# A change to a kernel

A Trainium2 kernel in Tile. Each change is traced through the code before it is run; then its result is given, and at the end why.

## The inputs

From the reference program:

~~~python
kernel_name = 'mk_xattn_ffn_d2_seqx_r8_9b742b'
~~~

The reference program's inputs, by name, type and shape:

~~~text
x: float32 [128, 64, 128]
ctx_1024: float32 [128, 64, 128]
mask_SxS2_ik0: int32 [64, 64]
mask_Bx1x1xS2_if1: int32 [128, 1, 1, 64]
L0_xattn_Wq: float32 [128, 128]
L0_xattn_bq: float32 [128]
L0_xattn_Wk: float32 [128, 128]
L0_xattn_bk: float32 [128]
L0_xattn_Wv: float32 [128, 128]
L0_xattn_bv: float32 [128]
L0_xattn_Wo: float32 [128, 128]
L0_xattn_bo: float32 [128]
L0_ffn_Wr: float32 [8, 128]
L0_ffn_Wqkv: float32 [8, 128, 384]
L0_ffn_Wo: float32 [8, 128, 128]
L1_xattn_sa_wq: float32 [128, 128]
L1_xattn_sa_bq: float32 [128]
L1_xattn_sa_wk: float32 [128, 128]
L1_xattn_sa_bk: float32 [128]
L1_xattn_sa_wv: float32 [128, 128]
L1_xattn_sa_bv: float32 [128]
L1_xattn_sa_wo: float32 [128, 128]
L1_xattn_sa_bo: float32 [128]
L1_xattn_ca_wq: float32 [128, 128]
L1_xattn_ca_bq: float32 [128]
L1_xattn_ca_wk: float32 [128, 128]
L1_xattn_ca_bk: float32 [128]
L1_xattn_ca_wv: float32 [128, 128]
L1_xattn_ca_bv: float32 [128]
L1_xattn_ca_wo: float32 [128, 128]
L1_xattn_ca_bo: float32 [128]
L1_xattn_ff_w1: float32 [128, 512]
L1_xattn_ff_b1: float32 [512]
L1_xattn_ff_w2: float32 [512, 128]
L1_xattn_ff_b2: float32 [128]
L1_xattn_g1: float32 [128]
L1_xattn_b1: float32 [128]
L1_xattn_g2: float32 [128]
L1_xattn_b2: float32 [128]
L1_xattn_g3: float32 [128]
L1_xattn_b3: float32 [128]
L1_ffn_router_w: float32 [16, 128]
L1_ffn_bias: float32 [16]
L1_ffn_gate_w: float32 [16, 128, 128]
L1_ffn_up_w: float32 [16, 128, 128]
L1_ffn_down_w: float32 [16, 128, 128]
L1_ffn_sh_gate_w: float32 [128, 256]
L1_ffn_sh_up_w: float32 [128, 256]
L1_ffn_sh_down_w: float32 [256, 128]
~~~

## The kernel

This version passes the check below. Parts that the changes do not touch are left out, as marked.

~~~python
import math
from contextlib import ExitStack, contextmanager
import numpy as np
import concourse.bass as bass
import concourse.tile as tile
from concourse import mybir
from concourse.masks import make_identity
from concourse._compat import with_exitstack
F32 = mybir.dt.float32
I32 = mybir.dt.int32
AF = mybir.ActivationFunctionType
ALU = mybir.AluOpType
AX = mybir.AxisListType
PSUM = bass.MemoryType.PSUM
DRAM = bass.MemoryType.DRAM
P = 128
S = 64
NB = 8
CH = NB * S
T = CH // P
NH = 16
HD = P // NH
NP = NH // 2
NR = 4
E0 = 8
KT = 8
ROT = 64
E1 = 16
NG, TKG, TOPK = 4, 2, 4
EPG = E1 // NG
NEG = -1.0e30
HUGE = 3.0e38
VECS = [
# ... lines 34 to 38 left out
ROWS = [
# ... lines 40 to 47 left out
C_M4, C_BM, C_RK, C_COS, C_SIN, C_TRI, C_END = 0, 4, 132, 134, 198, 262, 518
# ... lines 49 to 68 left out
class Banks:
    def __init__(self, pool, slots):
        self.tile, self.slots = pool.tile, slots
class Buf:
    def __init__(self, pool, shape, name, tag, slots, dtype, real=None, turn=None):
        self.name, self.turn, self.line = name, turn, False
        self.pool, self.shape, self.tag, self.slots, self.dtype, self.real = pool, shape, tag, slots, dtype, real
        self.writers, self.readers, self.left, self.free_at, self.slot = [], [], 0, 0.0, None
class View:
    def __init__(self, buf, shadow, steps=()):
        self.buf, self.shadow, self.steps = buf, shadow, steps
    def __getitem__(self, k):
        return View(self.buf, self.shadow[k], self.steps + (("__getitem__", (k,), {}),))
    def rearrange(self, pattern, **kw):
        return View(self.buf, rearranged(self.shadow, pattern, **kw), self.steps + (("rearrange", (pattern,), kw),))
    def unsqueeze(self, i):
        return View(self.buf, np.expand_dims(self.shadow, i), self.steps + (("unsqueeze", (i,), {}),))
    def to_broadcast(self, shape):
        return View(self.buf, np.broadcast_to(self.shadow, shape), self.steps + (("to_broadcast", (shape,), {}),))
    def place(self):
        v = self.buf.real
        for name, args, kw in self.steps:
            v = getattr(v, name)(*args, **kw)
        return v
def elements(v):
    shape = v.shadow.shape if isinstance(v, View) else v.shape
    return math.prod(shape[1:])
# ... lines 96 to 99 left out
class Op:
    def __init__(self, n, engine, chunk):
        self.n, self.engine, self.chunk = n, engine, chunk
        self.calls, self.us, self.late, self.mode = [], 0.0, 0.1, None
        self.deps, self.then, self.waits, self.ready, self.start, self.end = set(), [], 0, 0.0, 0.0, 0.0
        self.bufs, self.news, self.line_up, self.done = [], [], [], False
class Plan:
    def __init__(self, tc, window, prompt=(), pace=0):
        self.prompt, self.pace = prompt, pace
        self.tc, self.nc, self.window = tc, tc.nc, window
        self.ops, self.chunk, self.group = [], 0, None
        self.tags, self.turns = {}, {}
        nc = tc.nc
# ... lines 113 to 120 stand in the diff
            turn[0] += 1
            turn = (turn, turn[0])
        return View(Buf(pool, shape, name, tag, slots, dtype, turn=turn), np.broadcast_to(np.int8(0), shape))
    def held(self, tile):
        return View(Buf(None, list(tile.shape), None, None, 0, None, tile), np.broadcast_to(np.int8(0), list(tile.shape)))
    @contextmanager
    def one(self, us=None, line_up=()):
        self.group = []
        yield
        calls, self.group = self.group, None
        op = self._add(calls, us)
        op.line_up = [v.buf for v in line_up]
        for b in op.line_up:
            b.line = True
# ... lines 135 to 140 left out
    def _add(self, calls, us):
        op = Op(len(self.ops), calls[0][0], self.chunk)
        op.calls = calls
# ... lines 144 to 146 left out
        outs, ins = [], []
        for engine, _, method, args, kw in calls:
# ... lines 149 to 179 left out
    def free_slots(self, b):
        return self.tags.setdefault((id(b.pool), b.tag), [0.0] * b.slots)
# ... lines 182 to 186 left out
    def run(self):
# ... lines 188 to 195 left out
        cand = {e: [op for op in ops if not op.waits and op.engine == e] for e in "VAGTY"}
# ... lines 197 to 201 left out
        order, done = [], 0
        while done < len(ops):
            oldest = min(c for c, n in left_of.items() if n)
            best = None
            for e, c in cand.items():
                pick = None
                for op in c:
                    if op.chunk > oldest + self.window:
                        continue
# ... lines 211 to 220 stand in the diff
                        continue
                    if pick is None or t < pick[0] - 0.02 or (t < pick[0] + 0.02 and op.rank < pick[1].rank):
                        pick = (t, op)
# ... lines 224 to 234 stand in the diff
                if b.line:
                    lines[b.tag].pop(0)
            for b in op.line_up:
                lines.setdefault(b.tag, []).append(b)
            us = op.us
            if op.engine == "T" and op.mode != mode:
# ... lines 241 to 260 left out
        order.sort(key=lambda op: (op.start, op.n))
# ... lines 262 to 271 left out
class Recorder:
    def __init__(self, plan, eng, name):
        self.plan, self.eng, self.name = plan, eng, name
    def __getattr__(self, method):
        return lambda *args, **kw: self.plan.record(self.name, self.eng, method, args, kw)
def duration(engine, method, out, args, kw):
    n = elements(out)
    if engine == "T":
        if method == "transpose":
            return 0.11, 0.3, (128, False)
        lhsT, rhs = kw["lhsT"], kw["rhs"]
        k, m = (lhsT.shadow if isinstance(lhsT, View) else lhsT).shape[:2]
        one = max(0.00084 * n, 0.00087 * max(m, 64))
# ... lines 285 to 306 stand in the diff
    nc.sync.dma_start(out=cst, in_=a["consts"])
    vec = const.tile([P, len(VECS) + 4], F32, name="vec")
    nc.sync.dma_start(out=vec, in_=a["vecs"])
    col = {n: vec[:, i : i + 1] for i, n in enumerate(VECS)}
    ff_b1 = [vec[:, len(VECS) + i : len(VECS) + i + 1] for i in range(4)]
# ... lines 312 to 315 left out
    nc.scalar.dma_start(out=rows_t, in_=a["rows"].unsqueeze(0).to_broadcast([P, len(ROWS), P]))
    row = {n: rows_t[:, i, :] for i, n in enumerate(ROWS)}
    over_t = lambda r: r.unsqueeze(1).to_broadcast([P, T, P])
    ones = const.tile([P, S], F32, name="ones")
    nc.vector.memset(ones, 1.0)
# ... lines 321 to 337 stand in the diff
            G.tensor_tensor(rs, rs, same(2), ALU.add)
            V.reciprocal(rs, rs)
# ... lines 340 to 359 stand in the diff
            pl.V.tensor_scalar(dst, p, gamma, beta, ALU.mult, ALU.add)
# ... lines 361 to 369 stand in the diff
                nc.gpsimd.memset(t[:S, :, :, HD : HD + 1], 1.0)
                nc.gpsimd.memset(t[S:, :, :, V1 + HD : V1 + HD + 1], 1.0)
            self.v_bd = [pl.held(t) for t in v_bd]
            self.bk = {}
            for w in ("L0_xattn_", "L1_xattn_sa_", "L1_xattn_ca_"):
# ... lines 375 to 390 stand in the diff
                    A.activation(kx[:, h], psk, AF.Identity, bias=self.bk[w][:, h : h + 1], scale=place)
                else:
# ... lines 393 to 399 stand in the diff
            for g in range(2):
                psv = m([P, 4, NP, 2, HD], "psv")
                with pl.one():
                    for j in range(4):
                        b = 4 * g + j
                        for u in range(2):
                            T_.matmul(
                                psv[u * S : (u + 1) * S, j].rearrange("p a h d -> p (a h d)"),
                                lhsT=kvT[:, b * S : (b + 1) * S], rhs=wv, start=True, stop=True,
# ... lines 409 to 422 stand in the diff
                            for g in range(NR):
                                part = slice(32 * g, 32 * g + 32)
                                T_.matmul(
                                    pss[g][j * S : (j + 1) * S, i].rearrange("p h k -> p (h k)"),
                                    lhsT=q[part, b * S : (b + 1) * S], rhs=kx[part, :, b * S : (b + 1) * S],
                                    start=True, stop=True,
                                )
                for g in range(NR):
                    s = sc[g]
# ... lines 432 to 438 stand in the diff
                for hf in range(2):
                    for i in range(2):
                        at = 2 * hf + i
                        with pl.one():
                            for p in range(4):
                                g, h = 2 * hf + p // 2, 2 * (p % 2)
                                T_.transpose(pst[at][:, p], sc[g][:, i, h : h + 2].rearrange("p h k -> p (h k)"), ident)
                        A.activation(e[at], pst[at], AF.Exp)
                        with pl.one():
                            for p in range(4):
                                for j in range(2):
                                    pair = 4 * hf + p
                                    T_.matmul(
                                        pso[j * S : (j + 1) * S, i, 2 * pair : 2 * pair + 2].rearrange("p h d -> p (h d)"),
                                        lhsT=e[at][:, p, j * S : (j + 1) * S], rhs=vb[:, 4 * n + 2 * i + j, pair, :],
                                        start=True, stop=True,
                                    )
                rc = pl.new(sb, [P, 2, NH], "rc", 2)
# ... lines 457 to 463 stand in the diff
                A.activation(aT[:, 2 * n * P : 2 * (n + 1) * P], psa.rearrange("p i f -> p (i f)"), AF.Identity, bias=bv)
            psw = m([P, T, P], "psw")
            with pl.one():
                for t in range(T):
                    T_.matmul(psw[:, t], lhsT=aT[:, t * P : (t + 1) * P], rhs=wo, start=True, stop=True)
            V.tensor_tensor(dst, resid, psw, ALU.add)
    def biases(m, raw):
        nc.vector.tensor_copy(m, raw)
        nc.vector.tensor_scalar(m, m, 0.0, NEG, ALU.is_equal, ALU.mult)
    def query_key_mask(pool, src):
        raw = pool.tile([P, S], I32, name="qk_raw")
        for j in range(2):
            nc.sync.dma_start(out=raw[j * S : (j + 1) * S], in_=src)
# ... lines 477 to 494 stand in the diff
            one, sb = pool("ra1"), pool("ra2")
            ps = banks(pool, a=4, b=4)
            pl = Plan(tc, 3)
            V, A, G, T_ = pl.V, pl.A, pl.G, pl.T
# ... lines 499 to 506 left out
            nc.vector.tensor_copy(spread, ident.unsqueeze(2).to_broadcast([P, P, KT]))
# ... lines 508 to 514 stand in the diff
                            psl, lhsT=wr[:, P - E0 - E0 * j : 2 * P - E0 - E0 * j],
                            rhs=zT[j // NB][:, (j % NB) * S : (j % NB + 1) * S], start=j == 0, stop=j == NS - 1,
# ... lines 517 to 519 left out
                A.activation(sig, psl, AF.Sigmoid)
                top = pl.new(sb, [P, KT], "top", 1)
# ... lines 522 to 525 left out
                V.tensor_scalar(taken, left, 0.0, None, ALU.is_lt)
                cum = pl.new(sb, [P, S], "cum", 1)
                V.tensor_tensor_scan(cum, ones[:, :S], taken, 0.0, ALU.mult, ALU.add)
                V.tensor_tensor(rows[:, 0, :], cum, taken, ALU.mult)
                return z, rows
            def slots(t):
                return t.rearrange("p (e b r) -> p b e r", e=E0, b=NB)
# ... lines 533 to 540 stand in the diff
                if c % 2 == 0:
                    zs, rows = route(c // 2)
                z = zs[c % 2]
                psr = na([P, 4, 2, S], "psr")
# ... lines 545 to 600 left out
                pss, psv = nb([P, 4, P], "ra_pss"), nb([P, 4, P], "ra_psv")
# ... lines 602 to 610 left out
                sc = ns([P, 4, P], "sc")
# ... lines 612 to 622 left out
                pst = nb([P, 4, P], "ra_pst")
# ... lines 624 to 628 left out
                psa = nb([P, CH], "ra_psa")
# ... lines 630 to 641 left out
                with pl.one():
                    for t in range(4):
                        T_.transpose(psy[:, t], xp[:, t * P : (t + 1) * P], ident)
                y = ns([P, 4, P], "y")
                A.copy(y, psy)
                psz = nb([P, T, P], "psz")
                with pl.one():
                    for t in range(4):
                        T_.matmul(
# ... lines 651 to 857 stand in the diff
    p = np.arange(P)
    c[p, C_M4 + p // HD % NR] = 1.0
    same = p[:, None] // KT == p[None, :] // KT
    c[:, C_BM : C_BM + P] = np.where(same & (p[:, None] >= p[None, :]), 0.0, -1.0e30)
# ... lines 862 to 871 left out
def kernel(**inputs):
# ... lines 873 to 876 left out
    n_seq = g["x"].shape[0]
# ... lines 878 to 901 left out
~~~

## The check

Each version is built for the chip and then run in the instruction-level simulator with its race detector on. The run must end, and the outputs must be finite and agree with the reference within bounds. A version can fail by a data race, a semaphore race, a deadlock, NaN or inf, wrong values, a read of memory that it has not written, or a refusal by the build. The simulator fills memory that was never written with NaN and refuses most reads of bytes that still belong to an earlier tile. Tile gives a tile its slot at its first write; tiles of one tag take their slots in the order in which the code first writes them, while other ready work may be reordered; a deadlock over slots is found when the kernel is built.

## Change 1, to the kernel above

~~~diff
--- before.py
+++ after.py
@@ -113,8 +113,9 @@
         self.V, self.A, self.G, self.T, self.Y = (
             Recorder(self, e, n) for e, n in ((nc.vector, "V"), (nc.scalar, "A"), (nc.gpsimd, "G"), (nc.tensor, "T"), (nc.sync, "Y"))
         )
-    def new(self, pool, shape, name, slots, dtype=F32, tag=None, in_turn=False):
+    def new(self, pool, shape, name, slots=None, dtype=F32, tag=None, in_turn=False):
         tag = name if tag is None else tag
+        slots = pool.slots[tag] if isinstance(pool, Banks) else slots
         turn = None
         if in_turn:
             turn = self.turns.setdefault(tag, [0, 0])
@@ -211,10 +212,12 @@
                     t = max(free[e], op.ready)
                     if op.shares:
                         t = max(t, held_until["G" if e == "V" else "V"])
+                    same = {}
                     for b in op.news:
                         if b.turn and b.turn[1] != b.turn[0][1] + 1 or b.line and (lines.get(b.tag) or [None])[0] is not b:
                             t = math.inf
-                        t = max(t, min(self.free_slots(b)))
+                        t = max(t, sorted(self.free_slots(b))[same.get(b.tag, 0)])
+                        same[b.tag] = same.get(b.tag, 0) + 1
                         if b.tag in self.prompt and t < math.inf and not self.leaves(op, b):
                             t = math.inf
                     if t == math.inf:
@@ -224,11 +227,11 @@
                 if pick and (best is None or pick[0] < best[0]):
                     best = pick
             if best is None:
-                raise ValueError("no order: " + "; ".join(f"{op.engine} {op.calls[0][2]} {[b.tag for b in op.news]}" for c in cand.values() for op in c))
+                raise ValueError("no order: " + "; ".join(f"{op.engine} {op.chunk} {[b.name for b in op.bufs]} {[b.tag for b in op.news]}" for c in cand.values() for op in c if op.chunk <= oldest + self.window))
             t, op = best
             for b in op.news:
                 slots = self.tags[id(b.pool), b.tag]
-                b.slot = min((s for s in range(b.slots)), key=lambda s: slots[s])
+                b.slot = min(range(len(slots)), key=lambda s: slots[s])
                 slots[b.slot] = math.inf
                 if b.turn:
                     b.turn[0][1] += 1
@@ -285,22 +288,25 @@
         together = (4 if k <= 32 else 2 if k <= 64 else 1) * (2 if m <= 64 else 1)
         return 2 * one / together, 0.3, (min(k, 64) if k <= 32 else 128, m <= 64)
     if engine == "Y":
-        return 0.1, 3.0, None
-    for v in (*args[1:], *kw.values()):
-        if hasattr(v, "shape") or isinstance(v, View):
-            n = max(n, elements(v))
+        return 0.1, 2.5 + n * out.shadow.shape[0] * 5.0e-6 * 4, None
+    ins = [v for v in (*args[1:], *kw.values()) if hasattr(v, "shape") or isinstance(v, View)]
+    n = max([n, *map(elements, ins)])
     if engine == "A":
-        return 0.06 + n * 0.00083, 0.2, None
+        scaled = hasattr(kw.get("scale"), "shape") or isinstance(kw.get("scale"), View)
+        return (0.35 if scaled else 0.06) + n * 0.00083, 0.2, None
     if engine == "V":
-        return 0.06 + n / 960, 0.15, None
-    return (1.0 if kw.get("op") == ALU.pow or ALU.pow in args else 0.1 + n * 0.0019), 0.1, None
+        return 0.06 + n / 960 + (0.12 if method == "tensor_scalar" and len(ins) == 3 and n > P else 0.0), 0.15, None
+    if kw.get("op") == ALU.pow or ALU.pow in args:
+        return 1.0, 0.1, None
+    whole = [v for v in ins if isinstance(v, View) and not any(k[0] == "to_broadcast" for k in v.steps)]
+    return 0.1 + n * (0.0023 if len(whole) > 1 and min(map(elements, whole)) == n else 0.0019), 0.1, None
 @with_exitstack
 def two_layers(ctx: ExitStack, tc: tile.TileContext, a: dict, out: bass.AP):
     nc = tc.nc
     n_seq = a["x"].shape[0]
     NCH = n_seq // NB
     const = ctx.enter_context(tc.tile_pool(name="const", bufs=1))
-    stream = ctx.enter_context(tc.tile_pool(name="stream", bufs=1))
+    kept = ctx.enter_context(tc.tile_pool(name="kept", bufs=1, space=DRAM))
     ident = const.tile([P, P], F32, name="ident")
     make_identity(nc, ident)
     cst = const.tile([P, C_END], F32, name="cst")
@@ -321,17 +327,17 @@
     powers = const.tile([P, 4], F32, name="powers")
     for i, v in enumerate((-0.5, 0.5, 1.0e-5, -1.0)):
         nc.vector.memset(powers[:, i : i + 1], v)
-    x = [stream.tile([P, T, P], F32, name=f"x{c}", tag=f"x{c}") for c in range(NCH)]
-    cT = [stream.tile([P, CH], F32, name=f"cT{c}", tag=f"cT{c}") for c in range(NCH)]
-    def normed(pl, src, sb, affine=False):
+    x_mid = [kept.tile([P, T, P], F32, name=f"xm{c}", tag=f"xm{c}") for c in range(NCH)]
+    c_mid = [kept.tile([P, CH], F32, name=f"cm{c}", tag=f"cm{c}") for c in range(NCH)]
+    def normed(pl, src, sb, affine=False, role="", n=3):
         V, A, G = pl.V, pl.A, pl.G
-        st = pl.new(sb, [P, T, 6], "ln_st", 2)
-        mv = pl.new(sb, [P, T, 2], "ln_mv", 2)
+        st = pl.new(sb, [P, T, 6], "ln_st", 2, tag="ln_st" + role)
+        mv = pl.new(sb, [P, T, 2], "ln_mv", 2, tag="ln_mv" + role)
         for t in range(T):
             V.bn_stats(st[:, t], src[:, t])
         for t in range(T):
             V.bn_aggr(mv[:, t], st[:, t])
-        rs = pl.new(sb, [P, T], "ln_rs", 2)
+        rs = pl.new(sb, [P, T], "ln_rs", 2, tag="ln_rs" + role)
         same = lambda i: powers[:, i : i + 1].to_broadcast([P, T])
         if affine:
             G.tensor_tensor(rs, mv[:, :, 1], same(1), ALU.pow)
@@ -340,20 +346,20 @@
         else:
             G.tensor_tensor(rs, mv[:, :, 1], same(2), ALU.add)
             G.tensor_tensor(rs, rs, same(0), ALU.pow)
-        off = pl.new(sb, [P, T], "ln_off", 2)
+        off = pl.new(sb, [P, T], "ln_off", 2, tag="ln_off" + role)
         G.tensor_tensor(off, mv[:, :, 0], rs, ALU.mult)
         G.tensor_tensor(off, off, same(3), ALU.mult)
-        z = pl.new(sb, [P, T, P], "z", 3)
+        z = pl.new(sb, [P, T, P], "z", n, tag="z" + role)
         for t in range(T):
             A.activation(z[:, t], src[:, t], AF.Identity, bias=off[:, t : t + 1], scale=rs[:, t : t + 1])
         return z
-    def turned(pl, src, sb, ps, tag, gamma=None, beta=None, dst=None, in_turn=False):
-        p = pl.new(ps, [P, CH], "tr_ps", ps.slots[tag], tag=tag, in_turn=in_turn)
+    def turned(pl, src, sb, ps, tag, gamma=None, beta=None, dst=None, role="", n=2):
+        p = pl.new(ps, [P, CH], "tr_ps", tag=tag)
         with pl.one():
             for t in range(T):
                 pl.T.transpose(p[:, t * P : (t + 1) * P], src[:, t], ident)
         if dst is None:
-            dst = pl.new(sb, [P, CH], "zT", 2)
+            dst = pl.new(sb, [P, CH], "zT", n, tag="zT" + role)
         if gamma is None:
             pl.A.copy(dst, p)
         else:
@@ -361,9 +367,9 @@
         return dst
     V1 = HD + 1
     class Attention:
-        def __init__(self, pl, pool, ps, n_v, n_kx):
+        def __init__(self, pl, pool, ps, n_v, n_kx, s, t, o="o"):
             one = pool("at1")
-            self.pl, self.sb, self.ps, self.n_kx = pl, pool("at2"), ps, n_kx
+            self.pl, self.sb, self.ps, self.n_kx, self.s, self.t, self.o = pl, pool("at2"), ps, n_kx, s, t, o
             v_bd = [one.tile([P, NB, NP, 2 * V1], F32, name=f"v_bd{i}", tag=f"v_bd{i}") for i in range(n_v)]
             for t in v_bd:
                 nc.gpsimd.memset(t, 0.0)
@@ -375,16 +381,16 @@
                 self.bk[w] = one.tile([P, NR], F32, name=f"bk{len(self.bk)}", tag=f"bk{len(self.bk)}")
                 nc.vector.tensor_scalar(self.bk[w], cst[:, C_M4 : C_M4 + NR], col[w + "bk"], None, ALU.mult)
             self.n = 0
-        def run(self, c, zT, kvT, w, resid, dst, mask=None):
+        def run(self, c, zT, kvT, w, resid, dst, mask=None, role=""):
             names = ("Wq", "Wk", "Wv", "Wo") if w == "L0_xattn_" else ("wq", "wk", "wv", "wo")
             wq, wk, wv, wo = (mat[w + n] for n in names)
             bq, bk, bv = (col[f"{w}b{n}"] for n in "qkv")
             pl, sb, ps = self.pl, self.sb, self.ps
             V, A, G, T_ = pl.V, pl.A, pl.G, pl.T
-            m = lambda shape, name: pl.new(ps, shape, name, ps.slots["m"], tag="m")
+            m = lambda shape, name: pl.new(ps, shape, name, tag="m")
             psk = m([P, CH], "psk")
             T_.matmul(psk, lhsT=wk, rhs=kvT, start=True, stop=True)
-            kx = pl.new(sb, [P, NR, CH], "kx", self.n_kx)
+            kx = pl.new(sb, [P, NR, CH], "kx", self.n_kx, tag="kx" + role)
             for h in range(NR):
                 place = cst[:, C_M4 + h : C_M4 + h + 1]
                 if h < 2:
@@ -393,7 +399,7 @@
                     V.tensor_scalar(kx[:, h], psk, bk, place, ALU.add, ALU.mult)
             psq = m([P, CH], "psq")
             T_.matmul(psq, lhsT=wq, rhs=zT, start=True, stop=True)
-            q = pl.new(sb, [P, CH], "q", self.n_kx)
+            q = pl.new(sb, [P, CH], "q", self.n_kx, tag="q" + role)
             V.tensor_scalar(q, psq, bq, 1.0 / math.sqrt(HD), ALU.add, ALU.mult)
             vb = self.v_bd[self.n % len(self.v_bd)]
             self.n += 1
@@ -409,14 +415,14 @@
                             )
                 A.copy(vb[:S, 4 * g : 4 * g + 4, :, 0:HD], psv[:S, :, :, 0, :])
                 A.copy(vb[S:, 4 * g : 4 * g + 4, :, V1 : V1 + HD], psv[S:, :, :, 1, :])
-            aT = pl.new(sb, [P, CH], "aT", 3)
+            aT = pl.new(sb, [P, CH], "aT", self.n_kx, tag="aT" + role)
             for n in range(2):
-                pss = [pl.new(ps, [P, 2, NR, S], f"s{g}", 1) for g in range(NR)]
+                pss = [pl.new(ps, [P, 2, NR, S], "pss", tag=g) for g in self.s]
                 sc = [pl.new(sb, [P, 2, NR, S], "sc", 8) for g in range(NR)]
-                pst = [pl.new(ps, [P, 4, P], "pst", 2, tag="t") for i in range(4)]
+                pst = [pl.new(ps, [P, 4, P], "pst", tag=self.t) for i in range(4)]
                 e = [pl.new(sb, [P, 4, P], "e", 4) for i in range(4)]
-                pso = pl.new(ps, [P, 2, NH, V1], "pso", 1, tag="o")
-                with pl.one(line_up=[*sc, *pst, *e, pso]):
+                pso = pl.new(ps, [P, 2, NH, V1], "pso", tag=self.o)
+                with pl.one(line_up=[*sc, pso, *pst, *e]):
                     for i in range(2):
                         for j in range(2):
                             b = 4 * n + 2 * i + j
@@ -432,7 +438,7 @@
                     if mask is None:
                         A.copy(s, pss[g])
                     else:
-                        V.tensor_tensor(s, pss[g], mask(4 * c + 2 * n), ALU.add)
+                        V.tensor_tensor(s, pss[g], mask(2 * n), ALU.add)
                     mx = pl.new(sb, [P, 2, NR], "mx", 4)
                     V.tensor_reduce(mx, s, AX.X, ALU.max)
                     G.tensor_tensor(s, s, mx.unsqueeze(3).to_broadcast([P, 2, NR, S]), ALU.subtract)
@@ -457,7 +463,7 @@
                 V.reciprocal(rc, pso[:, :, :, HD])
                 at = pl.new(sb, [P, 2, NH, HD], "at", 2)
                 V.tensor_tensor(at, pso[:, :, :, 0:HD], rc.unsqueeze(3).to_broadcast([P, 2, NH, HD]), ALU.mult)
-                psa = pl.new(ps, [P, 2, P], "psa", 2, tag="t")
+                psa = pl.new(ps, [P, 2, P], "psa", tag=self.t)
                 with pl.one():
                     for i in range(2):
                         T_.transpose(psa[:, i], at[:, i].rearrange("p h d -> p (h d)"), ident)
@@ -477,18 +483,16 @@
         m = pool.tile([P, S], F32, name="qk_m")
         biases(m, raw)
         return lambda t: m.unsqueeze(1).unsqueeze(1).to_broadcast([P, 2, NR, S])
-    def key_mask(pool, src):
-        m = pool.tile([P, n_seq // 2, S], F32, name="k_m")
-        with tc.tile_pool(name="k_raw", bufs=1) as tmp:
-            raw = tmp.tile([P, n_seq // 2, S], I32, name="k_raw")
-            two = src.rearrange("(t j) k -> j t k", j=2)
-            for j in range(2):
-                nc.sync.dma_start(
-                    out=raw[j * S : (j + 1) * S], in_=two[j].unsqueeze(0).to_broadcast([S, n_seq // 2, S])
-                )
-            biases(m, raw)
+    def key_mask(pl, sb, c, src):
+        raw = pl.new(sb, [P, T, S], "k_raw", 1, dtype=I32)
+        two = src[c * NB : (c + 1) * NB].rearrange("(t j) k -> j t k", j=2)
+        for j in range(2):
+            pl.Y.dma_start(out=raw[j * S : (j + 1) * S], in_=two[j].unsqueeze(0).to_broadcast([S, T, S]))
+        m = pl.new(sb, [P, T, S], "k_m", 2, in_turn=True)
+        pl.V.tensor_copy(m, raw)
+        pl.V.tensor_scalar(m, m, 0.0, NEG, ALU.is_equal, ALU.mult)
         return lambda t: m[:, t : t + 2].unsqueeze(2).to_broadcast([P, 2, NR, S])
-    def routed_attention():
+    def routed_attention(x):
         NS = 2 * NB
         with ExitStack() as st:
             pool = lambda name, bufs=1, **kw: st.enter_context(tc.tile_pool(name=name, bufs=bufs, **kw))
@@ -508,7 +512,7 @@
             def route(g):
                 z = [normed(pl, xs[2 * g + i], sb) for i in range(2)]
                 zT = [turned(pl, t, sb, ps, "b") for t in z]
-                psl = pl.new(ps, [P, S], "psl", 4, tag="b")
+                psl = pl.new(ps, [P, S], "psl", tag="b")
                 with pl.one():
                     for j in range(NS):
                         T_.matmul(
@@ -533,8 +537,8 @@
             def natural(t):
                 return t.rearrange("p (b e r) -> p b e r", e=E0, b=NB)
             xs = [pl.held(t) for t in x]
-            na = lambda shape, name: pl.new(ps, shape, name, 4, tag="a")
-            nb = lambda shape, name: pl.new(ps, shape, name, 4, tag="b")
+            na = lambda shape, name: pl.new(ps, shape, name, tag="a")
+            nb = lambda shape, name: pl.new(ps, shape, name, tag="b")
             ns = lambda shape, name, n=2: pl.new(sb, shape, name, n)
             for c in range(NCH):
                 pl.chunk = c
@@ -651,207 +655,215 @@
                             psz[:, t], lhsT=gated[:, t].rearrange("p u s -> p (u s)"), rhs=y[:, t], start=True, stop=True
                         )
                 V.tensor_tensor(xs[c], xs[c], psz, ALU.add)
+                pl.Y.dma_start(out=pl.held(x_mid[c]), in_=xs[c])
             pl.run()
-    def decoder():
+    def second_layer():
         with ExitStack() as st:
             pool = lambda name, bufs=1, **kw: st.enter_context(tc.tile_pool(name=name, bufs=bufs, **kw))
-            one, sb = pool("de1"), pool("de2")
-            ps = banks(pool, s0=1, s1=1, s2=1, s3=1, t=2, o=1, m=1)
-            pl = Plan(tc, 4, prompt="m", pace=20)
-            w1 = one.tile([P, 4, P], F32, name="w1")
-            nc.sync.dma_start(out=w1, in_=a["L1_xattn_ff_w1"].rearrange("i (f o) -> i f o", f=4))
-            w2 = one.tile([P, 4, P], F32, name="w2")
-            nc.scalar.dma_start(out=w2, in_=a["L1_xattn_ff_w2"].rearrange("(f i) o -> i f o", f=4))
-            shift = one.tile([P, 2, P], F32, name="shift")
-            nc.vector.tensor_tensor(shift[:, 0], row["L1_xattn_b1"], row["L1_xattn_ca_bo"], ALU.add)
-            nc.vector.tensor_tensor(shift[:, 1], row["L1_xattn_b2"], row["L1_xattn_ff_b2"], ALU.add)
-            qk = query_key_mask(one, a["mask_SxS2_ik0"])
-            km = key_mask(one, a["mask_Bx1x1xS2_if1"])
-            attend = Attention(pl, pool, ps, 3, 3)
-            xs, cs = [pl.held(t) for t in x], [pl.held(t) for t in cT]
-            def moved(zn, gamma, shift):
-                r = pl.new(sb, [P, T, P], "r", 4)
-                pl.G.tensor_tensor(r, zn, over_t(gamma), ALU.mult)
-                pl.G.tensor_tensor(r, r, over_t(shift), ALU.add)
-                return r
+            one, sb, dram = pool("la1"), pool("la2"), pool("la_d", space=DRAM)
+            ps = banks(pool, a=4, m=3, y=1)
+            pl = Plan(tc, 5, prompt="m", pace=25)
+            decoder = decoder_block(pl, pool, one, sb, ps)
+            experts = expert_layer(pl, one, sb, dram, ps)
             for c in range(NCH):
                 pl.chunk = c
-                z = normed(pl, xs[c], sb)
-                zT = turned(pl, z, sb, ps, "m")
-                r = pl.new(sb, [P, T, P], "r", 4)
-                pl.G.tensor_tensor(r, z, over_t(row["L1_xattn_sa_bo"]), ALU.add)
-                attend.run(c, zT, zT, "L1_xattn_sa_", r, r, qk)
-                z = normed(pl, r, sb, affine=True)
-                zT = turned(pl, z, sb, ps, "m", col["L1_xattn_g1"], col["L1_xattn_b1"])
-                r = moved(z, row["L1_xattn_g1"], shift[:, 0])
-                attend.run(c, zT, cs[c], "L1_xattn_ca_", r, r, km)
-                z = normed(pl, r, sb, affine=True)
-                zT = turned(pl, z, sb, ps, "m", col["L1_xattn_g2"], col["L1_xattn_b2"])
-                r = moved(z, row["L1_xattn_g2"], shift[:, 1])
-                h = []
-                for f in range(4):
-                    ph = pl.new(ps, [P, CH], "ph", 1, tag="m")
-                    pl.T.matmul(ph, lhsT=w1[:, f], rhs=zT, start=True, stop=True)
-                    h.append(pl.new(sb, [P, CH], "h", 6))
-                    pl.A.activation(h[f], ph, AF.Relu, bias=ff_b1[f])
-                po = pl.new(ps, [P, T, P], "po", 1, tag="m")
-                with pl.one():
-                    for t in range(T):
-                        for f in range(4):
-                            pl.T.matmul(po[:, t], lhsT=h[f][:, t * P : (t + 1) * P], rhs=w2[:, f], start=f == 0, stop=f == 3)
-                pl.V.tensor_tensor(r, r, po, ALU.add)
-                r = moved(normed(pl, r, sb, affine=True), row["L1_xattn_g3"], row["L1_xattn_b3"])
-                pl.G.tensor_tensor(xs[c], xs[c], r, ALU.add)
+                x = pl.new(sb, [P, T, P], "x", 5)
+                pl.Y.dma_start(out=x, in_=pl.held(x_mid[c]))
+                cT = pl.new(sb, [P, CH], "cT", 3)
+                pl.Y.dma_start(out=cT, in_=pl.held(c_mid[c]))
+                decoder(c, x, cT)
+                experts(c, x)
             pl.run()
-    def experts():
-        with ExitStack() as st:
-            pool = lambda name, bufs=1, **kw: st.enter_context(tc.tile_pool(name=name, bufs=bufs, **kw))
-            one = pool("mo1", 1)
-            wg = one.tile([P, E1 + 2, P], F32, name="wg")
-            wu = one.tile([P, E1 + 2, P], F32, name="wu")
-            wd = one.tile([P, E1 + 2, P], F32, name="wd")
-            nc.sync.dma_start(out=wg[:, :E1], in_=a["L1_ffn_gate_w"].rearrange("e d f -> d e f"))
-            nc.scalar.dma_start(out=wu[:, :E1], in_=a["L1_ffn_up_w"].rearrange("e d f -> d e f"))
-            nc.sync.dma_start(out=wd[:, :E1], in_=a["L1_ffn_down_w"].rearrange("e f d -> f e d"))
-            nc.sync.dma_start(out=wg[:, E1:], in_=a["L1_ffn_sh_gate_w"].rearrange("d (u f) -> d u f", u=2))
-            nc.scalar.dma_start(out=wu[:, E1:], in_=a["L1_ffn_sh_up_w"].rearrange("d (u f) -> d u f", u=2))
-            nc.sync.dma_start(out=wd[:, E1:], in_=a["L1_ffn_sh_down_w"].rearrange("(u f) d -> f u d", u=2))
-            rw = one.tile([P, E1], F32, name="rw")
-            nc.sync.dma_start(out=rw, in_=a["L1_ffn_router_wT"])
-            bias = one.tile([P, E1], F32, name="r_bias")
-            nc.sync.dma_start(out=bias, in_=a["L1_ffn_bias"].unsqueeze(0).to_broadcast([P, E1]))
-            tri = cst[:, C_TRI : C_TRI + E1 * E1].rearrange("p (i j) -> p i j", i=E1)
-            sb, dram = pool("mo2"), pool("mo_d", space=DRAM)
-            ps = banks(pool, h=2, u=2, y=1, m=2, pt=1)
-            pl = Plan(tc, 3)
-            V, A, G, T_ = pl.V, pl.A, pl.G, pl.T
-            def rank(v, n, name):
-                dims = [P, T, n, n]
-                other, own = v.unsqueeze(2).to_broadcast(dims), v.unsqueeze(3).to_broadcast(dims)
-                gt = pl.new(sb, dims, f"{name}_gt", 2)
-                eq = pl.new(sb, dims, f"{name}_eq", 2)
-                V.tensor_tensor(gt, other, own, ALU.is_gt)
-                V.tensor_tensor(eq, other, own, ALU.is_equal)
-                G.tensor_tensor(eq, eq, tri[:, :n, :n].unsqueeze(1).to_broadcast(dims), ALU.mult)
-                V.tensor_tensor(gt, gt, eq, ALU.add)
-                r = pl.new(sb, [P, T, n], f"{name}_r", 2)
-                V.tensor_reduce(r, gt, AX.X, ALU.add)
-                return r
-            def route(z):
-                psl = pl.new(ps, [P, T, E1], "r_psl", 2, tag="m", in_turn=True)
+    def decoder_block(pl, pool, one, sb, ps):
+        w1 = one.tile([P, 4, P], F32, name="w1")
+        nc.sync.dma_start(out=w1, in_=a["L1_xattn_ff_w1"].rearrange("i (f o) -> i f o", f=4))
+        w2 = one.tile([P, 4, P], F32, name="w2")
+        nc.scalar.dma_start(out=w2, in_=a["L1_xattn_ff_w2"].rearrange("(f i) o -> i f o", f=4))
+        shift = one.tile([P, 2, P], F32, name="shift")
+        nc.vector.tensor_tensor(shift[:, 0], row["L1_xattn_b1"], row["L1_xattn_ca_bo"], ALU.add)
+        nc.vector.tensor_tensor(shift[:, 1], row["L1_xattn_b2"], row["L1_xattn_ff_b2"], ALU.add)
+        qk = query_key_mask(one, a["mask_SxS2_ik0"])
+        attend = Attention(pl, pool, ps, 2, 1, ("a",) * NR, "m", "a")
+        def moved(zn, gamma, shift, role):
+            r = pl.new(sb, [P, T, P], "r", 1, tag="r" + role)
+            pl.G.tensor_tensor(r, zn, over_t(gamma), ALU.mult)
+            pl.G.tensor_tensor(r, r, over_t(shift), ALU.add)
+            return r
+        def run(c, x, cT):
+            z = normed(pl, x, sb, role="0", n=1)
+            zT = turned(pl, z, sb, ps, "m", role="0", n=1)
+            r = pl.new(sb, [P, T, P], "r", 2, tag="r0")
+            pl.G.tensor_tensor(r, z, over_t(row["L1_xattn_sa_bo"]), ALU.add)
+            attend.run(c, zT, zT, "L1_xattn_sa_", r, r, qk, "0")
+            z = normed(pl, r, sb, affine=True, role="1", n=1)
+            zT = turned(pl, z, sb, ps, "m", col["L1_xattn_g1"], col["L1_xattn_b1"], role="1", n=1)
+            r = moved(z, row["L1_xattn_g1"], shift[:, 0], "1")
+            km = key_mask(pl, sb, c, a["mask_Bx1x1xS2_if1"])
+            attend.run(c, zT, cT, "L1_xattn_ca_", r, r, km, "1")
+            z = normed(pl, r, sb, affine=True, role="2", n=1)
+            zT = turned(pl, z, sb, ps, "m", col["L1_xattn_g2"], col["L1_xattn_b2"], role="2", n=1)
+            r = moved(z, row["L1_xattn_g2"], shift[:, 1], "2")
+            h = []
+            for f in range(4):
+                ph = pl.new(ps, [P, CH], "ph", tag="m")
+                pl.T.matmul(ph, lhsT=w1[:, f], rhs=zT, start=True, stop=True)
+                h.append(pl.new(sb, [P, CH], "h", 1, tag=f"h{f}"))
+                pl.A.activation(h[f], ph, AF.Relu, bias=ff_b1[f])
+            po = pl.new(ps, [P, T, P], "po", tag="m")
+            with pl.one():
+                for t in range(T):
+                    for f in range(4):
+                        pl.T.matmul(po[:, t], lhsT=h[f][:, t * P : (t + 1) * P], rhs=w2[:, f], start=f == 0, stop=f == 3)
+            pl.V.tensor_tensor(r, r, po, ALU.add)
+            r = moved(normed(pl, r, sb, affine=True, role="3", n=1), row["L1_xattn_g3"], row["L1_xattn_b3"], "3")
+            pl.G.tensor_tensor(x, x, r, ALU.add)
+        return run
+    def expert_layer(pl, one, sb, dram, ps):
+        wg = one.tile([P, E1 + 2, P], F32, name="wg")
+        wu = one.tile([P, E1 + 2, P], F32, name="wu")
+        wd = one.tile([P, E1 + 2, P], F32, name="wd")
+        nc.sync.dma_start(out=wg[:, :E1], in_=a["L1_ffn_gate_w"].rearrange("e d f -> d e f"))
+        nc.scalar.dma_start(out=wu[:, :E1], in_=a["L1_ffn_up_w"].rearrange("e d f -> d e f"))
+        nc.sync.dma_start(out=wd[:, :E1], in_=a["L1_ffn_down_w"].rearrange("e f d -> f e d"))
+        nc.sync.dma_start(out=wg[:, E1:], in_=a["L1_ffn_sh_gate_w"].rearrange("d (u f) -> d u f", u=2))
+        nc.scalar.dma_start(out=wu[:, E1:], in_=a["L1_ffn_sh_up_w"].rearrange("d (u f) -> d u f", u=2))
+        nc.sync.dma_start(out=wd[:, E1:], in_=a["L1_ffn_sh_down_w"].rearrange("(u f) d -> f u d", u=2))
+        rw = one.tile([P, E1], F32, name="rw")
+        nc.sync.dma_start(out=rw, in_=a["L1_ffn_router_wT"])
+        bias = one.tile([P, E1], F32, name="r_bias")
+        nc.sync.dma_start(out=bias, in_=a["L1_ffn_bias"].unsqueeze(0).to_broadcast([P, E1]))
+        tri = cst[:, C_TRI : C_TRI + E1 * E1].rearrange("p (i j) -> p i j", i=E1)
+        V, A, G, T_ = pl.V, pl.A, pl.G, pl.T
+        def rank(v, n, name):
+            dims = [P, T, n, n]
+            other, own = v.unsqueeze(2).to_broadcast(dims), v.unsqueeze(3).to_broadcast(dims)
+            gt = pl.new(sb, dims, f"{name}_gt", 2)
+            eq = pl.new(sb, dims, f"{name}_eq", 2)
+            V.tensor_tensor(gt, other, own, ALU.is_gt)
+            V.tensor_tensor(eq, other, own, ALU.is_equal)
+            G.tensor_tensor(eq, eq, tri[:, :n, :n].unsqueeze(1).to_broadcast(dims), ALU.mult)
+            V.tensor_tensor(gt, gt, eq, ALU.add)
+            r = pl.new(sb, [P, T, n], f"{name}_r", 2)
+            V.tensor_reduce(r, gt, AX.X, ALU.add)
+            return r
+        def route(z):
+            psl = pl.new(ps, [P, T, E1], "r_psl", tag="m")
+            with pl.one():
                 for t in range(T):
                     T_.matmul(psl[:, t], lhsT=z[:, t * P : (t + 1) * P], rhs=rw, start=True, stop=True)
-                scores = pl.new(sb, [P, T, E1], "scores", 2)
-                A.activation(scores, psl, AF.Tanh, scale=0.5)
-                V.tensor_scalar(scores, scores, 0.5, 0.5, ALU.mult, ALU.add)
-                s = pl.new(sb, [P, T, E1], "s", 2)
-                V.tensor_tensor(s, scores, bias.unsqueeze(1).to_broadcast([P, T, E1]), ALU.add)
-                sg = s.rearrange("p t (g u v) -> p t g u v", g=NG, u=2)
-                hi = pl.new(sb, [P, T, NG, 2], "hi", 2)
-                lo = pl.new(sb, [P, T, NG, 2], "lo", 2)
-                for u in range(2):
-                    V.tensor_tensor(hi[:, :, :, u], sg[:, :, :, u, 0], sg[:, :, :, u, 1], ALU.max)
-                    V.tensor_tensor(lo[:, :, :, u], sg[:, :, :, u, 0], sg[:, :, :, u, 1], ALU.min)
-                m1 = pl.new(sb, [P, T, NG], "m1", 2)
-                m2 = pl.new(sb, [P, T, NG], "m2", 2)
-                m3 = pl.new(sb, [P, T, NG], "m3", 2)
-                V.tensor_tensor(m1, hi[:, :, :, 0], hi[:, :, :, 1], ALU.max)
-                V.tensor_tensor(m2, hi[:, :, :, 0], hi[:, :, :, 1], ALU.min)
-                V.tensor_tensor(m3, lo[:, :, :, 0], lo[:, :, :, 1], ALU.max)
-                V.tensor_tensor(m2, m2, m3, ALU.max)
-                V.tensor_tensor(m1, m1, m2, ALU.add)
-                keep = rank(m1, NG, "g")
-                V.tensor_scalar(keep, keep, float(TKG), None, ALU.is_lt)
-                off = pl.new(sb, [P, T, NG], "off", 2)
-                V.tensor_scalar(off, keep, 1.0, None, ALU.subtract)
-                wide = [P, T, NG, EPG]
-                mk = pl.new(sb, [P, T, E1], "mk", 2)
-                mkg = mk.rearrange("p t (g j) -> p t g j", g=NG)
-                V.tensor_tensor(
-                    mkg, s.rearrange("p t (g j) -> p t g j", g=NG), keep.unsqueeze(3).to_broadcast(wide), ALU.mult
-                )
-                V.tensor_tensor(mkg, mkg, off.unsqueeze(3).to_broadcast(wide), ALU.add)
-                w = pl.new(sb, [P, T, E1], "w", 2)
-                for t in range(T):
-                    top = pl.new(sb, [P, 8], "top", 4)
-                    V.max(out=top, in_=mk[:, t])
-                    V.memset(top[:, TOPK:], HUGE)
-                    V.match_replace(out=w[:, t], in_to_replace=top, in_values=mk[:, t], imm_value=HUGE)
-                V.tensor_scalar(w, w, HUGE, None, ALU.is_equal)
-                V.tensor_tensor(w, w, scores, ALU.mult)
-                tot = pl.new(sb, [P, T], "tot", 2)
-                V.tensor_reduce(tot, w, AX.X, ALU.add)
-                V.tensor_scalar(tot, tot, 1.0e-20, None, ALU.add)
-                V.reciprocal(tot, tot)
-                V.tensor_scalar(tot, tot, 2.5, None, ALU.mult)
-                V.tensor_tensor(w, w, tot.unsqueeze(2).to_broadcast([P, T, E1]), ALU.mult)
-                psc = pl.new(ps, [E1, CH], "psc", 2, tag="m", in_turn=True)
+            scores = pl.new(sb, [P, T, E1], "scores", 2)
+            A.activation(scores, psl, AF.Tanh, scale=0.5)
+            V.tensor_scalar(scores, scores, 0.5, 0.5, ALU.mult, ALU.add)
+            s = pl.new(sb, [P, T, E1], "s", 2)
+            V.tensor_tensor(s, scores, bias.unsqueeze(1).to_broadcast([P, T, E1]), ALU.add)
+            sg = s.rearrange("p t (g u v) -> p t g u v", g=NG, u=2)
+            hi = pl.new(sb, [P, T, NG, 2], "hi", 2)
+            lo = pl.new(sb, [P, T, NG, 2], "lo", 2)
+            for u in range(2):
+                V.tensor_tensor(hi[:, :, :, u], sg[:, :, :, u, 0], sg[:, :, :, u, 1], ALU.max)
+                V.tensor_tensor(lo[:, :, :, u], sg[:, :, :, u, 0], sg[:, :, :, u, 1], ALU.min)
+            m1 = pl.new(sb, [P, T, NG], "m1", 2)
+            m2 = pl.new(sb, [P, T, NG], "m2", 2)
+            m3 = pl.new(sb, [P, T, NG], "m3", 2)
+            V.tensor_tensor(m1, hi[:, :, :, 0], hi[:, :, :, 1], ALU.max)
+            V.tensor_tensor(m2, hi[:, :, :, 0], hi[:, :, :, 1], ALU.min)
+            V.tensor_tensor(m3, lo[:, :, :, 0], lo[:, :, :, 1], ALU.max)
+            V.tensor_tensor(m2, m2, m3, ALU.max)
+            V.tensor_tensor(m1, m1, m2, ALU.add)
+            keep = rank(m1, NG, "g")
+            V.tensor_scalar(keep, keep, float(TKG), None, ALU.is_lt)
+            off = pl.new(sb, [P, T, NG], "off", 2)
+            V.tensor_scalar(off, keep, 1.0, None, ALU.subtract)
+            wide = [P, T, NG, EPG]
+            mk = pl.new(sb, [P, T, E1], "mk", 2)
+            mkg = mk.rearrange("p t (g j) -> p t g j", g=NG)
+            V.tensor_tensor(
+                mkg, s.rearrange("p t (g j) -> p t g j", g=NG), keep.unsqueeze(3).to_broadcast(wide), ALU.mult
+            )
+            V.tensor_tensor(mkg, mkg, off.unsqueeze(3).to_broadcast(wide), ALU.add)
+            w = pl.new(sb, [P, T, E1], "w", 2)
+            for t in range(T):
+                top = pl.new(sb, [P, 8], "top", 4)
+                V.max(out=top, in_=mk[:, t])
+                V.memset(top[:, TOPK:], HUGE)
+                V.match_replace(out=w[:, t], in_to_replace=top, in_values=mk[:, t], imm_value=HUGE)
+            V.tensor_scalar(w, w, HUGE, None, ALU.is_equal)
+            V.tensor_tensor(w, w, scores, ALU.mult)
+            tot = pl.new(sb, [P, T], "tot", 2)
+            V.tensor_reduce(tot, w, AX.X, ALU.add)
+            V.tensor_scalar(tot, tot, 1.0e-20, None, ALU.add)
+            V.reciprocal(tot, tot)
+            V.tensor_scalar(tot, tot, 2.5, None, ALU.mult)
+            V.tensor_tensor(w, w, tot.unsqueeze(2).to_broadcast([P, T, E1]), ALU.mult)
+            psc = pl.new(ps, [E1, CH], "psc", tag="m")
+            with pl.one():
                 for t in range(T):
                     T_.transpose(psc[:, t * P : (t + 1) * P], w[:, t], ident)
-                comb = pl.new(sb, [E1, CH], "comb", 2)
-                V.tensor_copy(comb, psc)
-                flat = pl.new(dram, [E1, CH], "comb_d", 2)
-                pl.Y.dma_start(out=flat, in_=comb)
-                all_w = []
-                for i in range(0, E1, 4):
-                    t = pl.new(sb, [P, 4, CH], "all_w", 6)
-                    pl.Y.dma_start(out=t, in_=flat[i : i + 4].unsqueeze(0).to_broadcast([P, 4, CH]))
-                    all_w += [t[:, k] for k in range(4)]
-                return all_w
-            xs = [pl.held(t) for t in x]
-            for c in range(NCH):
-                pl.chunk = c
-                zT = turned(pl, normed(pl, xs[c], sb), sb, ps, "m", in_turn=True)
-                all_w = route(zT)
-                py = pl.new(ps, [P, CH], "y", 1)
-                for e in range(E1 + 2):
-                    ph = pl.new(ps, [P, CH], "h", 2, in_turn=True)
-                    T_.matmul(ph, lhsT=wg[:, e], rhs=zT, start=True, stop=True)
-                    pu = pl.new(ps, [P, CH], "u", 2, in_turn=True)
-                    T_.matmul(pu, lhsT=wu[:, e], rhs=zT, start=True, stop=True)
-                    g = pl.new(sb, [P, CH], "mo_g", 4, in_turn=True)
-                    A.activation(g, ph, AF.Silu)
-                    if e < E1:
-                        G.tensor_tensor(g, g, all_w[e], ALU.mult)
-                    act = pl.new(sb, [P, CH], "mo_a", 3, in_turn=True)
-                    V.tensor_tensor(act, g, pu, ALU.mult)
-                    T_.matmul(py, lhsT=wd[:, e], rhs=act, start=e == 0, stop=e == E1 + 1)
-                yT = pl.new(sb, [P, CH], "yT", 2)
-                A.copy(yT, py)
-                pt = pl.new(ps, [P, T, P], "pt", 1)
-                with pl.one():
-                    for t in range(T):
-                        T_.transpose(pt[:, t], yT[:, t * P : (t + 1) * P], ident)
-                V.tensor_tensor(xs[c], xs[c], pt, ALU.add)
-                pl.Y.dma_start(out=pl.held(tokens(out, c)), in_=xs[c])
-            pl.run()
+            comb = pl.new(sb, [E1, CH], "comb", 1)
+            V.tensor_copy(comb, psc)
+            flat = pl.new(dram, [E1, CH], "comb_d", 2)
+            pl.Y.dma_start(out=flat, in_=comb)
+            all_w = []
+            for i in range(0, E1, 2):
+                t = pl.new(sb, [P, 2, CH], "all_w", 5)
+                pl.Y.dma_start(out=t, in_=flat[i : i + 2].unsqueeze(0).to_broadcast([P, 2, CH]))
+                all_w += [t[:, k] for k in range(2)]
+            return all_w
+        def run(c, x):
+            zT = turned(pl, normed(pl, x, sb, role="4", n=1), sb, ps, "m", role="4")
+            all_w = route(zT)
+            py = pl.new(ps, [P, CH], "y")
+            for e in range(E1 + 2):
+                ph = pl.new(ps, [P, CH], "gate", tag="m")
+                T_.matmul(ph, lhsT=wg[:, e], rhs=zT, start=True, stop=True)
+                pu = pl.new(ps, [P, CH], "up", tag="m")
+                T_.matmul(pu, lhsT=wu[:, e], rhs=zT, start=True, stop=True)
+                g = pl.new(sb, [P, CH], "mo_g", 3, in_turn=True)
+                A.activation(g, ph, AF.Silu)
+                if e < E1:
+                    G.tensor_tensor(g, g, all_w[e], ALU.mult)
+                act = pl.new(sb, [P, CH], "mo_a", 3, in_turn=True)
+                V.tensor_tensor(act, g, pu, ALU.mult)
+                T_.matmul(py, lhsT=wd[:, e], rhs=act, start=e == 0, stop=e == E1 + 1)
+            yT = pl.new(sb, [P, CH], "yT", 1)
+            A.copy(yT, py)
+            pt = pl.new(ps, [P, T, P], "pt", tag="m")
+            with pl.one():
+                for t in range(T):
+                    T_.transpose(pt[:, t], yT[:, t * P : (t + 1) * P], ident)
+            V.tensor_tensor(x, x, pt, ALU.add)
+            pl.Y.dma_start(out=pl.held(tokens(out, c)), in_=x)
+        return run
     def banks(pool, **slots):
         ps = pool("banks", space=PSUM)
         return Banks(ps, slots)
     def tokens(t, c):
         return t[c * NB : (c + 1) * NB].rearrange("(t u) s d -> (u s) t d", u=2)
-    def cross_attention():
+    def cross_attention(x):
         with ExitStack() as st:
             pool = lambda name, bufs=1, **kw: st.enter_context(tc.tile_pool(name=name, bufs=bufs, **kw))
             sb = pool("xa2")
             ps = banks(pool, s0=1, s1=1, s2=1, s3=1, t=2, o=1, m=1)
             pl = Plan(tc, 4, prompt="m", pace=6)
-            attend = Attention(pl, pool, ps, 3, 3)
-            xs, cs = [pl.held(t) for t in x], [pl.held(t) for t in cT]
+            attend = Attention(pl, pool, ps, 3, 3, ("s0", "s1", "s2", "s3"), "t")
+            xs = [pl.held(t) for t in x]
             for c in range(NCH):
                 pl.chunk = c
                 pl.Y.dma_start(out=xs[c], in_=tokens(a["x"], c))
                 t = pl.new(sb, [P, T, P], "ld", 3)
                 pl.Y.dma_start(out=t, in_=tokens(a["ctx_1024"], c))
-                turned(pl, t, None, ps, "m", dst=cs[c])
+                cT = pl.new(sb, [P, CH], "cT", 4)
+                turned(pl, t, None, ps, "m", dst=cT)
+                pl.Y.dma_start(out=pl.held(c_mid[c]), in_=cT)
                 zT = turned(pl, normed(pl, xs[c], sb), sb, ps, "m")
                 pl.G.tensor_tensor(xs[c], xs[c], over_t(row["L0_xattn_bo"]), ALU.add)
-                attend.run(c, zT, cs[c], "L0_xattn_", xs[c], xs[c])
+                attend.run(c, zT, cT, "L0_xattn_", xs[c], xs[c])
             pl.run()
-    cross_attention()
-    routed_attention()
-    decoder()
-    experts()
+    with tc.tile_pool(name="stream", bufs=1) as stream:
+        x = [stream.tile([P, T, P], F32, name=f"x{c}", tag=f"x{c}") for c in range(NCH)]
+        cross_attention(x)
+        routed_attention(x)
+    second_layer()
 def _constants():
     import numpy as np
     c = np.zeros((P, C_END), np.float32)
~~~

### Trace

1. The hunks in order.
- `new` takes the slot count of a PSUM tag from `pool.slots[tag]`.
- `run` counts several new buffers of one tag with `same`, lengthens its error text, and picks slots by `range(len(slots))`.
- `duration` changes its time estimates.
- `stream` leaves the outer scope, and DRAM tiles `x_mid` and `c_mid` arrive.
- `normed` and `turned` gain roles (tags) and counts.
- `Attention` takes PSUM tag names and roles. Its `aT` count follows `n_kx`, `line_up` is reordered, and the mask index becomes `2 * n`.
- `key_mask` becomes per-chunk.
- `routed_attention` stores `x_mid`.
- Decoder and experts merge into `second_layer` with banks a=4, m=3, y=1.
- `cross_attention` stores `c_mid` from a 4-slot `cT`.
- The driver opens `stream` around the first two stages only.

2. New signature. Does any call leave `slots` as None on an SBUF or DRAM pool? The `sb` and `dram` calls in the diff all give a number. The calls without one use `ps`, a `Banks`. Tags looked up: cross s0..s3, t, o, m; routed a, b; second layer a, m, y. `pl.new(ps, [P, CH], "y")` uses its name as its tag. Every key exists.

3. `same`. The score op opens four buffers of tag "a". `sorted(...)[0..3]` asks for the first to fourth free times, so all four slots must be free. Then each pick sets its slot to `math.inf` and the next `min` takes another. In cross the tags s0..s3 differ, so each index is 0. Correct.

4. `duration`. For "Y", `out.shadow` needs a View. The DMA outputs are `raw[...]`, `x`, `cT`, `flat`, `t`, `xs[c]` and `pl.held(...)`, all Views. `max([n, *map(elements, ins)])` is never empty. These numbers steer order and slot choice. Dependencies are recorded elsewhere, and Tile makes the semaphores.

5. PSUM space: 4+3+1 = 8 banks, the whole PSUM. `pss` is 2·4·64 fp32 = 2048 bytes, one bank; `pso` is 2·16·9·4 = 1152; `psv`, `po` and `pt` are 2048. Each fits a bank. `py` alone uses tag "y", so its accumulation over e = 0..17 shares its bank with no other matmul. The Trainium skill's PSUM page says a second group's first matmul, with `start=True`, clears written bits for the whole bank on the quadrants it writes; here none is interleaved in that bank. `po` runs f = 0..3 inside each t, so its groups finish one by one.

6. Can "a" deadlock, since `pss` takes all four slots and `pso` needs one? Take halves A, B, C. After A's four copies to `sc`, B may take all four, and its copies fill `sc` to 8. C may then hold all four while its `sc` waits for A's. A's `sc` tiles are read by A's four transposes into `pst`, from which the `AF.Exp` activations fill the four `e` slots without needing A's `pso` to finish. C's copies can then proceed, and the first one frees an "a" slot. A's `pso` needs the minimum free time; a fourth `pss` set D needs all four. A's `pso` is ready by then, since C's `sc` came only after A's `pst`, so it takes the slot before D. `line_up` gives `pso`, `pst` and `e` in the order of the score ops. No cycle appears here.

7. Can "m" deadlock with three slots? `gate`, `up`, `pst`, `psa`, `psk` and others share it, and `prompt="m"` makes each allocation pass `self.leaves(op, b)`. The body of `leaves` is left out. The four `r_psl` matmuls and the four `psc` transposes are now each one grouped op, so each is judged as a unit. A `gate` leaves through Silu into `mo_g` and an `up` through the product into `mo_a`, three slots each, in turn. Nothing printed shows a cycle.

8. Single slots across chunks. `v_bd` alternates: sa of chunk c uses index 2c, so v_bd0, and ca uses v_bd1; accesses to held buffers are ordered by recording. `kx0` and `zT0` have one slot, so chunk c+1 waits for c unless it overtakes. `k_raw` has one slot without turn while `k_m` is in turn: a `k_raw` of c+1 taken before c's would block. Both loads have no earlier producer, so they tie, and `op.rank` decides. Such blocking is possible for `all_w` too: 8 tiles per chunk over 5 slots, freed pair by pair as e advances. Ties go to the lower rank, whose definition is left out. A rank that follows chunk order closes the `k_raw` tie; that cannot be verified.

9. SBUF of `second_layer`, bytes per partition.
- la1: 3·9216 + 2048 + 2048 + 1024 + 512 + 128 = 33408.
- at1: 2·4608 plus small tiles ≈ 9312.
- at2: kx 16384, q 4096, aT 4096, sc 16384, e 8192, at 2048, small 384 = 51584.
- la2: x 10240, cT 6144, z 10240, zT 6144+4096, r 4096+6144, masks 3072, h 8192 = 58368; router tiles about 4316; comb 2048, all_w 20480, mo_g 6144, mo_a 6144, yT 2048 = 36864; statistics about 1920; together about 101468.

The sum is about 195772 of the about 208 KiB the Trainium skill's SBUF page leaves after the descriptor scratch. That leaves about 17000 for `const`. Printed there: ident 512, cst 2072, ones 256, powers and vec small. Ten named rows make 5120 and twelve attention matrices, if they sit there, 6144, for about 14300. This fits by roughly 3 KiB, but the lengths of ROWS and of the matrix list are left out, so the total cannot be closed exactly.

10. DRAM hand-over. `c_mid[c]` is written from `cT` in cross after `turned(..., dst=cT)`; `x_mid[c]` is written after the last add of routed attention. Both are read in `second_layer` under the same index and shapes [P,T,P] and [P,CH]. The two plans hold separate `Buf` objects, so is the read ordered? The plans do not order it. The tiles themselves are Tile's, from a `space=DRAM` pool, and Tile tracks read-after-write on its tiles and emits the waits, as the `comb_d` round trip also needs. The DMA page's warning that one queue does not order two DMAs is met by those semaphores.

11. `stream` closes before `second_layer`, so its bytes are reused. The last reads are the `x_mid` stores; release depends on all accessors, so new tiles wait for them.

12. Mask values. The old mask used t = 4c+2n over all sequences. The new one loads `src[c*8:(c+1)*8]`, split "(t j) k", so t = 0..3 is the local pair. `mask(2 * n)` gives 0 and 2, each slicing two pairs. Both halves j=0,1 are written before `tensor_copy`. The copy from int32 to fp32 and the later `is_equal`, `mult` match `biases`. `qk` ignores its index.

13. Roles and values. `zT` is both query and key source in sa; `cT` is the key source in ca. `r0` is resid and dst, then a fresh `r1`, `r2`, `r3`. `x` takes `r` before `experts(c, x)`. No SBUF tag is shared by decoder and experts with different shapes: `r0` against `g_r`, `ln_off4` against `off`, `h0` against `hi`.

14. Weighing. No certain fault stands. The main doubts are the SBUF margin in step 9 and a scheduling dead end in steps 7 and 8, both resting on lines left out. The riskiest new access is the `x_mid` read, closed by Tile's tracking of the DRAM tile written by `pl.Y.dma_start(out=pl.held(x_mid[c]), in_=xs[c])`. The forecast is a pass.

Verdict before the run: it passes the check (chance of passing: 71 in 100).

### Result

The version passed the check. It also gave the right result on a Trainium2 chip.

## Why change 1 passed

A near version deadlocked:

~~~text
DeadlockException: Deadlock detected!
Tile all_w_12497 (needed by I-12498, InstDMACopy from kernel.py::269) is waiting for a slot of tag 'all_w.1' of pool 'la2' (bufs=1); all of that tag's slots are held by all_w_12075.
Tile po_12415 (needed by I-12416, InstMatmult from kernel.py::269) is waiting for a slot of tag 'm.0' of pool 'banks' (bufs=1); all of that tag's slots are held by gate_12357.
If the tiles on a line above must be live at the same time, raise bufs= for their tag or give some of them another tag.
  line 909, in kernel: with tile.TileContext(nc) as tc:
~~~

From that version to this one (the hunks that bear on the fault; 4 others are left out):

~~~diff
--- before.py
+++ after.py
@@ -114,6 +114,7 @@
             Recorder(self, e, n) for e, n in ((nc.vector, "V"), (nc.scalar, "A"), (nc.gpsimd, "G"), (nc.tensor, "T"), (nc.sync, "Y"))
         )
-    def new(self, pool, shape, name, slots, dtype=F32, tag=None, in_turn=False):
+    def new(self, pool, shape, name, slots=None, dtype=F32, tag=None, in_turn=False):
         tag = name if tag is None else tag
+        slots = pool.slots[tag] if isinstance(pool, Banks) else slots
         turn = None
         if in_turn:
@@ -231,5 +232,5 @@
             for b in op.news:
                 slots = self.tags[id(b.pool), b.tag]
-                b.slot = min((s for s in range(b.slots)), key=lambda s: slots[s])
+                b.slot = min(range(len(slots)), key=lambda s: slots[s])
                 slots[b.slot] = math.inf
                 if b.turn:
@@ -354,5 +355,5 @@
         return z
     def turned(pl, src, sb, ps, tag, gamma=None, beta=None, dst=None, role="", n=2):
-        p = pl.new(ps, [P, CH], "tr_ps", ps.slots[tag], tag=tag)
+        p = pl.new(ps, [P, CH], "tr_ps", tag=tag)
         with pl.one():
             for t in range(T):
@@ -387,5 +388,5 @@
             pl, sb, ps = self.pl, self.sb, self.ps
             V, A, G, T_ = pl.V, pl.A, pl.G, pl.T
-            m = lambda shape, name: pl.new(ps, shape, name, ps.slots["m"], tag="m")
+            m = lambda shape, name: pl.new(ps, shape, name, tag="m")
             psk = m([P, CH], "psk")
             T_.matmul(psk, lhsT=wk, rhs=kvT, start=True, stop=True)
@@ -662,5 +663,5 @@
             one, sb, dram = pool("la1"), pool("la2"), pool("la_d", space=DRAM)
             ps = banks(pool, a=4, m=3, y=1)
-            pl = Plan(tc, 5, prompt="m", pace=20)
+            pl = Plan(tc, 5, prompt="m", pace=25)
             decoder = decoder_block(pl, pool, one, sb, ps)
             experts = expert_layer(pl, one, sb, dram, ps)
@@ -705,9 +706,9 @@
             h = []
             for f in range(4):
-                ph = pl.new(ps, [P, CH], "ph", 2, tag="m")
+                ph = pl.new(ps, [P, CH], "ph", tag="m")
                 pl.T.matmul(ph, lhsT=w1[:, f], rhs=zT, start=True, stop=True)
                 h.append(pl.new(sb, [P, CH], "h", 1, tag=f"h{f}"))
                 pl.A.activation(h[f], ph, AF.Relu, bias=ff_b1[f])
-            po = pl.new(ps, [P, T, P], "po", 2, tag="m")
+            po = pl.new(ps, [P, T, P], "po", tag="m")
             with pl.one():
                 for t in range(T):
@@ -747,5 +748,5 @@
             return r
         def route(z):
-            psl = pl.new(ps, [P, T, E1], "r_psl", 2, tag="m")
+            psl = pl.new(ps, [P, T, E1], "r_psl", tag="m")
             with pl.one():
                 for t in range(T):
@@ -795,5 +796,5 @@
             V.tensor_scalar(tot, tot, 2.5, None, ALU.mult)
             V.tensor_tensor(w, w, tot.unsqueeze(2).to_broadcast([P, T, E1]), ALU.mult)
-            psc = pl.new(ps, [E1, CH], "psc", 2, tag="m")
+            psc = pl.new(ps, [E1, CH], "psc", tag="m")
             with pl.one():
                 for t in range(T):
@@ -812,9 +813,9 @@
             zT = turned(pl, normed(pl, x, sb, role="4", n=1), sb, ps, "m", role="4")
             all_w = route(zT)
-            py = pl.new(ps, [P, CH], "y", 1)
+            py = pl.new(ps, [P, CH], "y")
             for e in range(E1 + 2):
-                ph = pl.new(ps, [P, CH], "gate", 2, tag="m")
+                ph = pl.new(ps, [P, CH], "gate", tag="m")
                 T_.matmul(ph, lhsT=wg[:, e], rhs=zT, start=True, stop=True)
-                pu = pl.new(ps, [P, CH], "up", 2, tag="m")
+                pu = pl.new(ps, [P, CH], "up", tag="m")
                 T_.matmul(pu, lhsT=wu[:, e], rhs=zT, start=True, stop=True)
                 g = pl.new(sb, [P, CH], "mo_g", 3, in_turn=True)
@@ -827,5 +828,5 @@
             yT = pl.new(sb, [P, CH], "yT", 1)
             A.copy(yT, py)
-            pt = pl.new(ps, [P, T, P], "pt", 2, tag="m")
+            pt = pl.new(ps, [P, T, P], "pt", tag="m")
             with pl.one():
                 for t in range(T):
~~~

The easiest place to break was bank-slot choice for tag "m", now three slots wide. `free_slots` keeps one list per pool and tag, `[0.0] * b.slots`, sized by whichever buffer asks first. The time test reads that whole list, so placement must choose from the same list. `slots = pool.slots[tag] if isinstance(pool, Banks) else slots` gives every "m" buffer three slots, and `min(range(len(slots)), key=lambda s: slots[s])` searches them all.

The near version passed 2 for "ph", "po", "gate", "up" and others, while `turned` and the attention's `m` helper passed `ps.slots["m"]`, which is 3. With slots 0 and 1 at `math.inf` and slot 2 free, the time test accepts the op, yet `min` over `range(b.slots)` sees two infinities and returns 0. A held slot is booked twice. The message fits: `po_12415` waits for 'm.0', held by `gate_12357`. The other half, `all_w_12497` behind `all_w_12075`, likely closes the cycle, since a gate's Silu result is multiplied by `all_w[e]`.

The rule, from the code: the search for a slot must cover the list that the time test used. The near version also has `pace=20` against 25; no run separates the two edits. The build found the deadlock, so the near version gave no program for a chip.

The trace in hindsight. The forecast was right. Step 14 decided it, on steps 7 and 8 finding no printed dead end. Step 2 checked only that keys exist and that no count is None; it did not ask whether all buffers of one tag carry the same count, which is what the new line secures. Step 3 came close with the list and `min`, but only for tag "a". One number in step 9 is off: "router tiles about 4316" recounts to 4416, so the sum is 195872 and about 17000 bytes remain; the conclusion stands. Steps 7 and 8 rested on the left-out `leaves` and rank, step 9 on left-out lists. The pass settles the space doubt and shows that this order has no slot deadlock.

To carry over. When a hand-written planner tests a shared slot list for free time and then picks a slot, check that every buffer of the tag searches the same number of slots, above all when a tag's bank count is raised.
